# A change to a kernel

A Trainium2 kernel in raw Bass. Each change is traced through the code before it is run; then its result is given, and at the end why.

## The inputs

From the reference program:

~~~python
kernel_name = 'mk_seq_preln_d1_jaxref_r4_d279df'
_drawn_inputs = setup_inputs
def setup_inputs(seed: int=0):
    np.random.seed(seed)
    _w = jnp.asarray
    def _L0_attn_setup():
        import jax, jax.numpy as jnp
        import numpy as np
        N_HEADS = 16
        def _rope_tables(C, d_head):
            i = jnp.arange(d_head // 2, dtype=jnp.float32)
            theta = jnp.power(10000.0, -2.0 * (i - 1.0) / d_head)
            ang = jnp.arange(C, dtype=jnp.float32)[:, None] * theta[None, :]
            return (jnp.cos(ang), jnp.sin(ang))
        def _rotate(t, cos, sin):
            te, to = (t[..., 0::2], t[..., 1::2])
            re = te * cos - to * sin
            ro = te * sin + to * cos
            return jnp.stack([re, ro], axis=-1).reshape(t.shape)
        key = jax.random.key(seed)
        k1, k2, k3 = jax.random.split(key, 3)
        B, C, D = (2, 512, 256)
        x = jax.random.normal(k1, (B, C, D), dtype=jnp.float32)
        Wqkv = jax.random.normal(k2, (D, 3 * D), dtype=jnp.float32) * 0.02
        Wout = jax.random.normal(k3, (D, D), dtype=jnp.float32) * 0.02
        bout = jnp.zeros((D,), dtype=jnp.float32)
        return {'x': x, 'Wqkv': Wqkv, 'Wout': Wout, 'bout': bout}
    _L0_attn_in = _L0_attn_setup()
    def _L0_ffn_setup():
        import jax, jax.numpy as jnp
        import numpy as np
        D_MODEL = 256
        EXPERT_DIM = 128
        N_EXPERTS = 8
        TOP_K = 2
        def _sq_relu(h):
            return jnp.square(jax.nn.relu(h))
        key = jax.random.key(seed)
        ks = jax.random.split(key, 6)
        s = 0.02
        x = jax.random.normal(ks[0], (2, 512, D_MODEL), dtype=jnp.float32)
        Ws1 = jax.random.normal(ks[1], (D_MODEL, EXPERT_DIM), dtype=jnp.float32) * s
        Ws2 = jax.random.normal(ks[2], (EXPERT_DIM, D_MODEL), dtype=jnp.float32) * s
        W1 = jax.random.normal(ks[3], (N_EXPERTS, D_MODEL, EXPERT_DIM), dtype=jnp.float32) * s
        W2 = jax.random.normal(ks[4], (N_EXPERTS, EXPERT_DIM, D_MODEL), dtype=jnp.float32) * s
        Wr = jax.random.normal(ks[5], (D_MODEL, N_EXPERTS), dtype=jnp.float32) * s
        return {'x': x, 'Ws1': Ws1, 'Ws2': Ws2, 'W1': W1, 'W2': W2, 'Wr': Wr}
    _L0_ffn_in = _L0_ffn_setup()
    _d = {'L0_attn_x': _L0_attn_in['x'], 'L0_attn_Wqkv': _L0_attn_in['Wqkv'], 'L0_attn_Wout': _L0_attn_in['Wout'], 'L0_attn_bout': _L0_attn_in['bout'], 'L0_ffn_Ws1': _L0_ffn_in['Ws1'], 'L0_ffn_Ws2': _L0_ffn_in['Ws2'], 'L0_ffn_W1': _L0_ffn_in['W1'], 'L0_ffn_W2': _L0_ffn_in['W2'], 'L0_ffn_Wr': _L0_ffn_in['Wr']}
    _x0 = _d['L0_attn_x']
    _d['L0_attn_x'] = jax.random.normal(jax.random.fold_in(jax.random.key(seed), 1), (8, 1024, 256), dtype=_x0.dtype)
    del _x0
    return _d
def setup_inputs(seed=0):
    import zlib
    import numpy as np
    out = dict(_drawn_inputs(seed))
    spreads = {'L0_attn_bout': (0.0, 0.1)}
    factors = {}
    for name, (base, spread) in spreads.items():
        noise = np.random.default_rng([zlib.crc32(name.encode()), seed]).standard_normal(out[name].shape)
        drawn = base * np.exp(spread * noise) if base else spread * noise
        out[name] = jnp.asarray(drawn.astype(out[name].dtype))
    for name, factor in factors.items():
        out[name] = (out[name] * factor).astype(out[name].dtype)
    return out
~~~

## The kernel

This version passes the check below. Parts that the changes do not touch are left out, as marked.

~~~python
import concourse.bass as bass
from concourse import mybir
from contextlib import ExitStack
import numpy as np
F32 = mybir.dt.float32
BF16 = mybir.dt.bfloat16
I32 = mybir.dt.int32
ALU = mybir.AluOpType
ACT = mybir.ActivationFunctionType
AXIS_X = mybir.AxisListType.X
B, C, D = 8, 1024, 256
H, DH = 16, 16
HG = 4
G = H // HG
P = 128
NB = C // P
KC = D // P
E, F = 8, 128
HALF = C // 2
PARTS, TERMS = 3, 6
# ... lines 21 to 23 left out
RING = 3
CHUNKS = [
# ... lines 26 to 44 left out
PV_AT = {8: (0, 0), 10: (0, 1), 18: (1, 0), 20: (1, 1), 30: (2, 0), 31: (2, 1), 32: (2, 2),
         40: (3, 1), 42: (3, 0), 43: (3, 2), 47: (4, 0), 49: (4, 1)}
PV_LAST = {10, 20, 32, 43, 49}
# ... lines 48 to 73 stand in the diff
    return not (last and (kind == "xt" or kind == "qk" and g == G - 1))
def block(nc, x, w_qkv, w_out, b_out, ws1, ws2, w1, w2, wr, cos_in, sin_in, out):
    x_v = x.rearrange("b (n p) d -> b p n d", p=P)
    out_v = out.rearrange("b (n p) d -> b p n d", p=P)
    scratch = nc.dram_tensor("qk_parts", (2, PARTS, 2, DH * HG, C), BF16, kind="Internal").ap()
    with ExitStack() as ctx:
        def sb(name, shape, dt=F32):
            return ctx.enter_context(nc.sbuf_tensor(name, shape, dt))
        def ps(name, shape):
            return ctx.enter_context(nc.psum_tensor(name, shape, F32))
        def sem(name):
            return ctx.enter_context(nc.semaphore(name))
# ... lines 86 to 92 stand in the diff
        x_mid = sb("x_mid", [P, NB, D])
        y_sb = sb("y_sb", [P, 2, C])
        w_qk = sb("w_qk", [P, KC, G, P])
        swap = sb("swap", [P, P], BF16)
        w_v = sb("w_v", [P, KC, D])
        w_o = sb("w_o", [P, 2, D])
        ws1_sb = sb("ws1_sb", [P, KC, F])
        ws2_sb = sb("ws2_sb", [P, D])
        wr_sb = sb("wr_sb", [P, KC, E])
        cos_sb = sb("cos_sb", [P, C])
        sin_sb = sb("sin_sb", [P, C])
# ... lines 104 to 106 left out
        parts = sb("parts", [P, 2, PARTS, HALF], BF16)
        rest = sb("rest", [P, HALF])
        rot = sb("rot", [P, HALF])
        den = sb("den", [P, 2, NB, HG])
        rden = sb("rden", [P, NB, 2, HG])
        spread = [rest[:, :], rot[:, :]]
        stats = sb("stats", [P, NB, 6])
        mean_var = sb("mean_var", [P, 2, NB, 2])
        rstd = sb("rstd", [P, 2, NB])
# ... lines 116 to 122 stand in the diff
        gap = sb("gap", [P, NB])
        gap_exp = sb("gap_exp", [P, NB])
        weight = sb("weight", [P, NB])
        prob = sb("prob", [P, NB, E])
        routed = sb("routed", [1, 1])
        routed_i = sb("routed_i", [1, 1], I32)
# ... lines 129 to 138 stand in the diff
        stage_free = sem("stage_free")
        x_loaded = sem("x_loaded")
        plain_sent = sem("plain_sent")
        rot_sent = sem("rot_sent")
        stacked = [sem("stacked0"), sem("stacked1")]
        out_sent = sem("out_sent")
        scores_ready = sem("scores_ready")
        exp_done = sem("exp_done")
        masked = sem("masked")
        chunk_used = sem("chunk_used")
        y_ready = sem("y_ready")
        y_taken = sem("y_taken")
        spread_ready = sem("spread_ready")
        den_used = sem("den_used")
        full = {k: sem(f"{k}_full") for k in TILES}
        taken = {k: sem(f"{k}_taken") for k in TILES}
        xn_ready = sem("xn_ready")
        xn2_ready = sem("xn2_ready")
        middle_ready = sem("middle_ready")
        low_ready = sem("low_ready")
        x_acc_used = sem("x_acc_used")
        x_copied = sem("x_copied")
        gap_ready = sem("gap_ready")
        gap_exped = sem("gap_exped")
        weight_ready = sem("weight_ready")
        hidden_ready = sem("hidden_ready")
# ... lines 165 to 171 stand in the diff
        def at1(b, per, k):
# ... lines 173 to 178 stand in the diff
        @program.sync
        def _(sp):
            sp.dma_start(stage, w_qkv.rearrange("(k p) n -> p k n", p=P)[:, :, 0:2 * D]).then_inc(loaded, 16)
            sp.dma_start(x_in[:, :, :], x_v[0]).then_inc(x_loaded, 16)
            sp.dma_start(w_v[:, :, :], w_qkv.rearrange("(k p) n -> p k n", p=P)[:, :, 2 * D:3 * D]).then_inc(loaded, 16)
            sp.dma_start(cos_sb[:, :], cos_in).then_inc(loaded, 16)
            sp.dma_start(sin_sb[:, :], sin_in).then_inc(loaded, 16)
            wo_v = w_out.rearrange("(p a j d) n -> a j d p n", p=2, a=2, j=HG)
            for a in range(2):
                for j in range(HG):
                    sp.dma_start(w_o[32 * j + DH * a:32 * j + DH * (a + 1), :, :], wo_v[a, j]).then_inc(loaded, 16)
            sp.dma_start(bias[:, :], b_out.rearrange("(a n) -> a n", a=1).to_broadcast([P, D])).then_inc(loaded, 16)
            sp.dma_start(ws1_sb[:, :, :], ws1.rearrange("(k p) f -> p k f", p=P)).then_inc(loaded, 16)
            sp.dma_start(ws2_sb[:, :], ws2).then_inc(loaded, 16)
            sp.dma_start(wr_sb[:, :, :], wr.rearrange("(k p) e -> p k e", p=P)).then_inc(loaded, 16)
            def send_parts(b, g, outs=None):
                parity = g % 2
                if not (isinstance(b, int) and b == 0 and g == 0):
                    sp.wait_ge(stacked[1 - parity], at(b, 2 * 12 * 16, (g + parity) // 2 * 12 * 16))
                    sp.sem_inc(held["sp"], 1)
                for half in range(2):
                    for kind, sent in ((0, plain_sent), (1, rot_sent)):
                        sp.wait_ge(low_ready, at(b, 16, 4 * g + 2 * half + kind + 1))
                        sp.sem_inc(held["sp"], 1)
                        sp.dma_start(scratch[kind, :, :, :, half * HALF:(half + 1) * HALF].rearrange("c s r t -> (s r) c t"),
                                     parts[:, kind, :, :]).then_inc(sent, 16)
                    if outs is not None:
                        send_out(outs, half)
                if not (isinstance(b, int) and b == 0 and g < 2):
                    sp.wait_ge(scores_ready, at(b, G * NSTEP, (g - 1) * NSTEP))
                    sp.sem_inc(held["sp"], 1)
                for kind, sent in ((0, plain_sent), (1, rot_sent)):
                    sp.wait_ge(sent, at(b, 8 * 16, 2 * 16 * (g + 1)))
                    sp.sem_inc(held["sp"], 1)
                    src = scratch[kind].rearrange("c s (d h) t -> c s d (h t)", h=HG)
                    for side_no, runs in ((0, [(0, 1), (0, 1), (0, 1), (1, 1), (1, 1), (2, 1)]),
                                          (1, [(0, 3), (0, 2), (0, 1)])):
                        row = 0
                        if side_no == 0:
                            for part, copies in ((0, 3), (1, 2), (2, 1)):
# ... lines 219 to 221 left out
                                sp.dma_start(stack[row:row + copies * DH, parity, kind, 0, :], s).then_inc(stacked[parity], 16)
                                row += copies * DH
                        else:
                            for first, n in runs:
                                sp.dma_start(stack[row:row + n * DH, parity, kind, 1, :],
                                             src[0:n, 1]).then_inc(stacked[parity], 16)
                                row += n * DH
            def batch(b, first, last):
                for g in range(G):
# ... lines 231 to 234 left out
                    if g == 1 and not last:
                        sp.wait_ge(x_copied, at(b, 1, 1))
                        sp.sem_inc(held["sp"], 1)
                        sp.dma_start(x_in[:, :, :], x_v[b + 1]).then_inc(x_loaded, 16)
                if not first:
# ... lines 240 to 248 stand in the diff
            with sp.Fori(1, B - 1) as b:
                batch(b, False, False)
            batch(B - 1, False, True)
            for g in range(G):
                send_out(B - 1, g)
            sp.wait_ge(out_sent, at1(B, 16 * G, 0))
        @program.gpsimd
        def _(pool):
            nc.gpsimd.memset(ones[:, :], 1.0).then_inc(consts, 1)
            nc.gpsimd.memset(ident[:, :], 0.0).then_inc(consts, 1)
            nc.gpsimd.memset(swap[:, :], 0.0).then_inc(consts, 1)
# ... lines 260 to 268 left out
            def mask(b, g, c):
                for j in range(HG):
                    step = LAST_STEP[c] - (HG - 1 - j if c < 4 else 1 - j // 2)
                    pool.wait_ge(exp_done, at(b, G * NSTEP, g * NSTEP + step + 1))
# ... lines 273 to 328 left out
        def _(act):
# ... lines 330 to 335 left out
            def act_step(b, first, g, s, step):
                n = g * NSTEP + s
                act.wait_ge(scores_ready, at(b, G * NSTEP, n + 1))
                src = score_tile(n)
# ... lines 340 to 365 left out
        def _(pe):
            pe.wait_ge(loaded, 16 * LOADS)
            pe.wait_ge(consts, 7)
            def scores_step(b, first, g, s, step):
# ... lines 370 to 372 left out
                elif not first:
                    user = max(m for m in range(G * NSTEP) if m % RING == n)
                    pe.wait_ge(exp_done, at(b - 1, G * NSTEP, user + 1))
# ... lines 376 to 378 left out
                if step[0] == "den":
                    _, j, i = step
                    for half in range(2):
                        mm = nc.tensor.matmul(tile[:, half * HALF:(half + 1) * HALF], q[:, j, i * P:(i + 1) * P],
                                              k[:, j, half * HALF:(half + 1) * HALF], start=True, stop=True)
                else:
                    _, c, j = step
                    for h in ((j,) if c < 4 else (j, j + 1)):
                        for bank, col, i, q0, n in CHUNKS[c]:
                            col += (bank + h - j) * HALF
                            mm = nc.tensor.matmul(tile[:, col:col + n], k[:, h, i * P:(i + 1) * P], q[:, h, q0:q0 + n],
                                                  start=True, stop=True)
                mm.then_inc(scores_ready, 1)
            def heads_step(b, first, g, s):
                c, piece = PV_AT[s]
                bank, col, i, q0, n = CHUNKS[c][piece]
                col += bank * HALF
                if s in Y_FIRST and not (first and g == 0 and Y_FIRST[s] == 0):
                    pe.wait_ge(y_taken, at(b, 2 * G, 2 * g + Y_FIRST[s]))
                if g == 0:
                    pe.wait_ge(taken["v"], at(b, 4, i // 2 + 1))
                if c in MASKS:
                    done = sum(m for k, m in MASKS.items() if k <= c)
                    pe.wait_ge(masked, at(b, G * MASKS_UNIT, g * MASKS_UNIT + done))
                else:
                    pe.wait_ge(exp_done, at(b, G * NSTEP, g * NSTEP + LAST_STEP[c] + 1))
                o0 = q0 % HALF
                for j in range(HG):
                    h = g * HG + j
                    mm = nc.tensor.matmul(y_ps[32 * j:32 * j + 32, o0:o0 + n], v_sb[:, i, h, :, :],
                                          probs[:, (5 * g + c) % 2, j, col:col + n], start=s in Y_FIRST, stop=s in Y_LAST,
                                          tile_position=(0, 32 * j), skip_group_check=True)
                if s in PV_LAST:
                    mm.then_inc(chunk_used, 1)
                elif s in Y_LAST:
                    mm.then_inc(y_ready, 1)
            def v_tile(b, t, i):
                for k in range(KC):
                    mm = nc.tensor.matmul(side[:, i * D:(i + 1) * D], xnt[:, k, (2 * t + i) * P:(2 * t + i + 1) * P],
# ... lines 418 to 464 stand in the diff
                    for k in range(KC):
                        mm = nc.tensor.matmul(side[0:E, :], wr_sb[:, k, :], xn2t[:, k, cols], start=k == 0, stop=k == KC - 1)
                elif t < 4:
                    pe.sem_inc(held["pe"], 1)
                    for i in range(NB // 2):
                        mm = nc.tensor.transpose(side[:, i * E:(i + 1) * E], logits_t[:, i * P:(i + 1) * P], ident[0:E, 0:E])
                else:
# ... lines 472 to 487 stand in the diff
                pe.wait_ge(routed_ready, at(b, 1, 1))
                pe.sem_inc(held["pe"], 1)
                count = pe.value_load(routed_i[0:1, 0:1], min_val=0, max_val=C)
                with pe.If(count > 0):
                    with pe.Fori(0, E) as e:
                        base = at1(b, TILES["gen"], 0) + e * 12
                        pe.wait_ge(expert_loaded, at(b, 32 * E, 32) + e * 32)
                        pe.sem_inc(held["pe"], 1)
                        for pair in range(4):
                            pe.wait_ge(gate_ready, at(b, 4 * E, pair + 1) + e * 4)
                            pe.wait_ge(taken["gen"], base + 3 * pair)
                            for i in range(2):
                                mm = nc.tensor.transpose(side[:, i * P:(i + 1) * P], gate[:, i * P:(i + 1) * P], ident[:, :])
                            mm.then_inc(full["gen"], 1)
                            pe.wait_ge(taken["gen"], base + (3 * pair + 1))
                            for k in range(KC):
                                mm = nc.tensor.matmul(side[:, 0:2 * P], w1_now[:, k, :], xn2t[:, k, 2 * pair * P:2 * (pair + 1) * P],
                                                      start=k == 0, stop=k == KC - 1)
                            mm.then_inc(full["gen"], 1)
                            pe.wait_ge(taken["gen"], base + (3 * pair + 2))
                            for i in range(2):
                                mm = nc.tensor.matmul(side[:, i * D:(i + 1) * D], hidden[:, i * P:(i + 1) * P], w2_now[:, :],
                                                      start=True, stop=True)
                            mm.then_inc(full["gen"], 1)
                with pe.Else():
                    pe.sem_inc(full["gen"], TILES["gen"])
            def tile_of(b, g, kind, t):
                if kind == "qk":
                    return (b, 4 * (g + 1) + t) if g < G - 1 else (b + 1, t)
                if kind in ("norm", "acc"):
                    pair = PAIR_OF[g]
                    return b - pair, TILES[kind] // 2 * pair + t
                return (b if kind == "v" else b + 1 if kind == "xt" else b - 1), t
            def side_step(b, first, last, g, s, before):
# ... lines 522 to 528 left out
                if not second:
                    for k0, b0, n0 in before:
                        pe.wait_ge(taken[k0], (at1 if k0 in ("ffn", "gen") else at)(b0, TILES[k0], n0 + 1))
# ... lines 532 to 548 left out
            def batch(b, first, last):
                before = [("qk", b, 3)] + ([] if first else [("ffn", b - 2, TILES["ffn"] - 1)])
                for g in range(G):
                    parity = g % 2
                    pe.wait_ge(stacked[parity], at(b, 2 * 12 * 16, (g // 2 + 1) * 12 * 16))
                    for s, step in enumerate(STEPS):
# ... lines 555 to 558 left out
                        if (g, s) == BRANCH and not first:
                            for k0, b0, n0 in before:
                                pe.wait_ge(taken[k0], at(b0, TILES[k0], n0 + 1))
                            experts(b - 1)
# ... lines 563 to 608 stand in the diff
                dve.drain()
            def inverse_root(n, var, result):
                v, a, y = (r[:, 0:n] for r in root)
                nc.vector.tensor_scalar(v, var, EPS, None, ALU.add)
                settle()
                nc.vector.tensor_scalar(a.bitcast(I32), v.bitcast(I32), 1, None, ALU.logical_shift_right)
                settle()
                nc.vector.tensor_scalar(y.bitcast(I32), a.bitcast(I32), -1.0, float(0x5f3759df), ALU.mult, ALU.add)
                settle()
                for i in range(3):
                    nc.vector.scalar_tensor_tensor(a, y, -0.5, y, ALU.mult, ALU.mult)
                    settle()
                    nc.vector.tensor_tensor(a, a, v, ALU.mult)
# ... lines 622 to 630 stand in the diff
                settle()
                inverse_root(NB, mean_var[:, which, :, 1], rstd[:, which, :])
# ... lines 633 to 639 stand in the diff
                if t == 0 and not first:
# ... lines 641 to 658 stand in the diff
                if low_before is not None:
                    dve.wait_ge(low_ready, low_before)
                nc.vector.tensor_tensor(rest[:, :], src, parts[:, kind, 0, :], ALU.subtract)
# ... lines 662 to 680 stand in the diff
                    split(1, rot[:, :], None)
                    middle(1)
            def reciprocals(b, g):
                dve.wait_ge(exp_done, at(b, G * NSTEP, (g + 1) * NSTEP))
# ... lines 685 to 695 left out
            def take_y(b, g, t):
                if t == 0:
                    dve.wait_ge(y_ready, at(b, G, g + 1))
                else:
                    dve.wait_ge(chunk_used, at(b, 5 * G, 5 * (g + 1)))
                y = y_sb[:, g // 2, (1 - t) * HALF:(2 - t) * HALF]
                if g % 2 == 0:
                    nc.vector.tensor_copy(y, y_ps[:, :]).then_inc(y_taken, 1)
# ... lines 704 to 730 stand in the diff
                elif t in (1, 3):
                    blocks = slice(t // 2 * NB // 2, (t // 2 + 1) * NB // 2)
                    nc.vector.tensor_copy(logits[:, blocks, :], side[:, 0:NB // 2 * E].rearrange("p (i e) -> p i e", e=E)
                                          ).then_inc(taken["route"], 1)
                else:
                    nc.vector.tensor_reduce(routed[:, :], side[0:1, 0:NB], AXIS_X, ALU.add).then_inc(taken["route"], 1)
                    settle()
                    nc.vector.tensor_copy(routed_i[:, :], routed[:, :]).then_inc(routed_ready, 1)
                if t == 3:
                    settle()
                    for i in range(NB):
                        nc.vector.max(top[:, i, :], logits[:, i, :])
                    settle()
                    nc.vector.tensor_tensor(gap[:, :], top[:, :, 1], top[:, :, 0], ALU.subtract).then_inc(gap_ready, 1)
            def route(b):
                dve.wait_ge(gap_exped, at(b, 1, 1))
                nc.vector.tensor_scalar(weight[:, :], gap_exp[:, :], 1.0, None, ALU.add)
                settle()
# ... lines 749 to 766 stand in the diff
                count = dve.value_load(routed_i[0:1, 0:1], min_val=0, max_val=C)
                with dve.If(count > 0):
                    for i in range(NB):
                        nc.vector.tensor_scalar(prob[:, i, :], logits[:, i, :], top[:, i, 0:1], weight[:, i:i + 1],
                                                ALU.is_equal, ALU.mult)
                    settle()
                    with dve.Fori(0, E) as e:
                        base = at(b, TILES["gen"], 0) + e * 12
                        for pair in range(4):
                            for i in range(2):
                                last = nc.vector.tensor_copy(gate[:, i * P:(i + 1) * P],
                                                             prob[:, 2 * pair + i, bass.ds(e, 1)].to_broadcast([P, P]))
                            last.then_inc(gate_ready, 1)
                            settle()
                            dve.wait_ge(full["gen"], base + (3 * pair + 1))
# ... lines 782 to 794 stand in the diff
                    dve.sem_inc(taken["gen"], TILES["gen"])
                    dve.sem_inc(gate_ready, 4 * E)
                settle()
            def batch(b, first, last):
                for g in range(G):
                    b0, g0 = (b, g - 1) if g else (b - 1, G - 1)
                    for s in range(NSTEP):
# ... lines 802 to 804 left out
                        if kind == "norm" and t == 0:
                            if g == 2:
                                reciprocals(b0, g0)
                            spread_reciprocals(at(b, 16, 12 if g == 1 else 16))
# ... lines 809 to 821 stand in the diff
                            v_tile(b, first, t)
                        elif kind == "xt":
                            xt_tile(b + 1, t)
                        elif kind == "qk":
                            b1, g1 = (b, g + 1) if g < G - 1 else (b + 1, 0)
# ... lines 827 to 842 left out
            dve.sem_inc(taken["ffn"], 1)
            dve.sem_inc(taken["gen"], 1)
            dve.wait_ge(loaded, 16 * LOADS)
            for k in range(KC):
                for g in range(G):
                    for a in range(2):
                        src = stage[:, k, a * D + g * HG * DH:a * D + (g + 1) * HG * DH].rearrange("p (h d) -> p d h", d=DH)
                        dst = w_qk[:, k, g, a * HG * DH:(a + 1) * HG * DH].rearrange("p (d h) -> p d h", h=HG)
                        last = nc.vector.tensor_copy(dst, src)
            last.then_inc(weights_ready, 1)
            dve.wait_ge(weights_ready, 1)
# ... lines 854 to 865 stand in the diff
            batch(B - 1, False, True)
            last_b = B - 1
# ... lines 868 to 887 stand in the diff
    i = np.arange(DH // 2, dtype=np.float32)
    theta = np.power(np.float32(10000.0), np.float32(-2.0) * (i - np.float32(1.0)) / np.float32(DH))
    angle = np.arange(C, dtype=np.float32)[None, :] * theta[:, None]
    d = (np.arange(P) % (DH * HG)) // HG
# ... lines 892 to 912 left out
~~~

## The check

Each version is built for the chip and then run in the instruction-level simulator with its race detector on. The run must end, and the outputs must be finite and agree with the reference within bounds. A version can fail by a data race, a semaphore race, a deadlock, NaN or inf, wrong values, a read of memory that it has not written, or a refusal by the build. The simulator fills memory that was never written with NaN and refuses most reads of bytes that still belong to an earlier tile.

## Change 1, to the kernel above

~~~diff
--- before.py
+++ after.py
@@ -48,26 +48,27 @@
 Y_FIRST, Y_LAST = {8: 0, 42: 1}, {40, 49}
 TAKE_Y = 41
 SIDE = [
-    {0: ("v", 0), 2: ("v", 1), 4: ("v", 2), 6: ("v", 3),
-     12: ("qk", 0), 19: ("qk", 1), 22: ("qk", 2), 28: ("qk", 3)},
-    {0: ("qk", 0), 7: ("qk", 1), 11: ("qk", 2), 17: ("qk", 3), 22: ("norm", 0), 24: ("norm", 1),
+    {0: ("v", 0), 4: ("v", 1), 8: ("v", 2), 12: ("v", 3),
+     16: ("qk", 0), 22: ("qk", 1), 26: ("qk", 2), 34: ("qk", 3)},
+    {0: ("qk", 0), 7: ("qk", 1), 11: ("qk", 2), 18: ("qk", 3), 22: ("norm", 0), 24: ("norm", 1),
      26: ("acc", 0), 28: ("acc", 1), 34: ("acc", 2), 36: ("acc", 3)},
-    {0: ("qk", 0), 4: ("t2", 0), 7: ("qk", 1), 9: ("t2", 1), 11: ("qk", 2), 15: ("t2", 2), 17: ("qk", 3),
-     19: ("t2", 3), 21: ("route", 0), 23: ("route", 1), 25: ("route", 2), 27: ("route", 3),
-     29: ("norm", 0), 33: ("norm", 1), 35: ("route", 4), 36: ("acc", 0), 38: ("acc", 1), 41: ("acc", 2),
+    {0: ("qk", 0), 5: ("t2", 0), 7: ("qk", 1), 9: ("t2", 1), 11: ("qk", 2), 15: ("t2", 2), 17: ("qk", 3),
+     19: ("t2", 3), 21: ("route", 0), 24: ("route", 1), 26: ("route", 2), 28: ("route", 3),
+     31: ("norm", 0), 33: ("norm", 1), 35: ("acc", 0), 37: ("acc", 1), 39: ("route", 4), 41: ("acc", 2),
      44: ("acc", 3)},
-    {0: ("xt", 0), 2: ("xt", 1), 4: ("xt", 2), 6: ("xt", 3), 11: ("qk", 0), 14: ("ffn", 0), 16: ("ffn", 1),
-     19: ("qk", 1), 21: ("qk", 2), 24: ("ffn", 2), 27: ("qk", 3), 29: ("ffn", 3), 33: ("ffn", 4),
-     35: ("ffn", 5), 37: ("ffn", 6), 39: ("ffn", 7)},
+    {0: ("xt", 0), 3: ("xt", 1), 6: ("xt", 2), 9: ("xt", 3), 11: ("qk", 0), 16: ("ffn", 0), 18: ("qk", 1),
+     21: ("ffn", 1), 23: ("qk", 2), 27: ("ffn", 2), 29: ("qk", 3), 32: ("ffn", 3), 35: ("ffn", 4),
+     37: ("ffn", 5), 39: ("ffn", 6), 44: ("ffn", 7)},
 ]
 IN_TWO = {("v", 0), ("v", 1), ("v", 2), ("v", 3), ("qk", 0), ("qk", 2)}
+FFN = [("up", 0), ("up", 1), ("down", 0), ("up", 2), ("down", 1), ("up", 3), ("down", 2), ("down", 3)]
 PAIR_OF = {1: 1, 2: 0}
 TILES = {"v": 4, "xt": 4, "qk": 4 * G, "norm": 4, "acc": 8, "t2": 4, "route": 5, "ffn": 8, "gen": 12 * E}
 STATS2 = (1, 44)
-STATS1 = (2, 33)
+STATS1 = {(2, 2): 0, (2, 6): 1, (2, 10): 2, (2, 14): 3, (2, 46): 4}
 COPY = (1, 44)
-GAP = (2, 28)
-BRANCH = (2, 46)
+GAP = (2, 36)
+BRANCH = (3, 12)
 def runs(kind, g, first, last):
     if first and (kind in ("t2", "route", "ffn") or kind in ("norm", "acc") and PAIR_OF[g] == 1):
         return False
@@ -86,7 +87,7 @@
         stack = sb("stack", [P, 2, 2, 2, HG * C], BF16)
         probs = sb("probs", [P, 2, HG, C])
         x_in = sb("x_in", [P, NB, D])
-        xn = sb("xn", [P, 2, D])
+        xn = sb("xn", [P, 2, 2, D])
         xnt = sb("xnt", [P, KC, C])
         v_sb = sb("v_sb", [P, NB, H, 2, DH])
         x_acc = sb("x_acc", [P, NB, D])
@@ -116,7 +117,7 @@
         root = [sb(f"root{i}", [P, NB]) for i in range(3)]
         xn2t = sb("xn2t", [P, KC, C])
         hidden = sb("hidden", [P, 2 * P])
-        hidden2 = sb("hidden2", [P, 2 * P])
+        hidden2 = sb("hidden2", [P, 2, 2 * P])
         logits_t = sb("logits_t", [E, HALF])
         logits = sb("logits", [P, NB, E])
         top = sb("top", [P, NB, 8])
@@ -129,10 +130,9 @@
         gate = sb("gate", [P, 2 * P])
         w1_now = sb("w1_now", [P, KC, F])
         w2_now = sb("w2_now", [P, D])
-        y_out = sb("y_out", [P, 2, D])
         scores = ps("scores", [P, RING, 2 * HALF])
         y_ps = ps("y_ps", [P, HALF])
-        side = ps("side", [P, HALF])
+        side = ps("side", [P, HALF])[:, :]
         loaded = sem("loaded")
         consts = sem("consts")
         weights_ready = sem("weights_ready")
@@ -165,7 +165,7 @@
         routed_ready = sem("routed_ready")
         expert_loaded = sem("expert_loaded")
         gate_ready = sem("gate_ready")
-        y_out_ready = sem("y_out_ready")
+        out_ready = sem("out_ready")
         program = ctx.enter_context(nc.Block())
         LOADS = 16
         held = {e: sem(f"held_{e}") for e in ("sp", "pool", "pe", "dve")}
@@ -173,6 +173,9 @@
             return b * per + k + 1
         def score_tile(n):
             return scores[:, n % RING, :]
+        def bank(n):
+            n %= 2 * RING
+            return scores[:, n // 2, n % 2 * HALF:(n % 2 + 1) * HALF]
         def at(b, per, k):
             return b * per + k
         stage = probs[:, 0, 0, 0:KC * 2 * D].rearrange("p (k n) -> p k n", k=KC)
@@ -240,9 +243,9 @@
                     for pair in range(0 if last else 2, G):
                         send_out(b - 1, pair)
             def send_out(b, g):
-                sp.wait_ge(y_out_ready, at(b, G, g + 1))
+                sp.wait_ge(out_ready, at(b, G, g + 1))
                 sp.sem_inc(held["sp"], 1)
-                sp.dma_start(out_v[b][:, 2 * g:2 * g + 2, :], y_out[:, :, :]).then_inc(out_sent, 16)
+                sp.dma_start(out_v[b][:, 2 * g:2 * g + 2, :], x_mid[:, 2 * g:2 * g + 2, :]).then_inc(out_sent, 16)
             sp.sem_inc(out_sent, 1)
             send_parts(0, 0)
             batch(0, True, False)
@@ -418,47 +421,47 @@
                                           w_v[:, k, :], start=k == 0, stop=k == KC - 1)
                 if i == 1:
                     mm.then_inc(full["v"], 1)
-            def xt_tile(b, t):
+            def xt_tile(b, t, side=side):
                 pe.wait_ge(xn_ready, at(b, 4, t + 1))
                 for k in range(KC):
                     for i in range(2):
-                        mm = nc.tensor.transpose(side[:, (2 * k + i) * P:(2 * k + i + 1) * P], xn[:, i, k * P:(k + 1) * P],
+                        mm = nc.tensor.transpose(side[:, (2 * k + i) * P:(2 * k + i + 1) * P], xn[:, t % 2, i, k * P:(k + 1) * P],
                                                  ident[:, :])
                 mm.then_inc(full["xt"], 1)
-            def qk_tile(b, g, t, k):
+            def qk_tile(b, g, t, k, side=side):
                 half = t // 2
                 if t % 2 == 0:
                     if t == 0 and k == 0 and g == 0:
                         pe.wait_ge(taken["xt"], at(b, 4, 4))
-                    mm = nc.tensor.matmul(side[:, :], w_qk[:, k, g, :], xnt[:, k, half * HALF:(half + 1) * HALF],
+                    mm = nc.tensor.matmul(side, w_qk[:, k, g, :], xnt[:, k, half * HALF:(half + 1) * HALF],
                                           start=k == 0, stop=k == KC - 1)
                     if k == 0:
                         return
                 else:
                     pe.wait_ge(low_ready, at(b, 16, 4 * g + t))
                     for i in range(PARTS):
-                        mm = nc.tensor.matmul(side[:, :], swap[:, :], parts[:, 0, i, :], start=i == 0, stop=i == PARTS - 1)
+                        mm = nc.tensor.matmul(side, swap[:, :], parts[:, 0, i, :], start=i == 0, stop=i == PARTS - 1)
                 mm.then_inc(full["qk"], 1)
-            def norm_tile(b, pair, t):
+            def norm_tile(b, pair, t, side=side):
                 pe.wait_ge(spread_ready, at(b, 4, 2 * pair + t + 1))
                 for i in range(NB // 2):
                     mm = nc.tensor.transpose(side[:, i * P:(i + 1) * P], spread[t][:, i * P:(i + 1) * P], ident[:, :])
                 mm.then_inc(full["norm"], 1)
-            def acc_tile(b, pair, t):
+            def acc_tile(b, pair, t, side=side):
                 if t == 0:
                     pe.wait_ge(taken["norm"], at(b, 4, 2 * pair + 2))
                 for i in range(2):
                     mm = nc.tensor.matmul(side[:, i * D:(i + 1) * D], y_sb[:, pair, (2 * t + i) * P:(2 * t + i + 1) * P],
                                           w_o[:, pair, :], start=True, stop=True)
                 mm.then_inc(full["acc"], 1)
-            def t2_tile(b, t):
+            def t2_tile(b, t, side=side):
                 pe.wait_ge(xn2_ready, at(b, 4, t + 1))
                 for k in range(KC):
                     for i in range(2):
-                        mm = nc.tensor.transpose(side[:, (2 * k + i) * P:(2 * k + i + 1) * P], xn[:, i, k * P:(k + 1) * P],
+                        mm = nc.tensor.transpose(side[:, (2 * k + i) * P:(2 * k + i + 1) * P], xn[:, t % 2, i, k * P:(k + 1) * P],
                                                  ident[:, :])
                 mm.then_inc(full["t2"], 1)
-            def route_tile(b, t):
+            def route_tile(b, t, side=side):
                 if t < 4 and t % 2 == 0:
                     cols = slice(t // 2 * HALF, (t // 2 + 1) * HALF)
                     pe.wait_ge(taken["t2"], at(b, 4, t + 2))
@@ -472,16 +475,16 @@
                     pe.wait_ge(weight_ready, at(b, 1, 1))
                     mm = nc.tensor.matmul(side[:, 0:NB], ones[:, :], weight[:, :], start=True, stop=True)
                 mm.then_inc(full["route"], 1)
-            def ffn_tile(b, t):
-                pair = t // 2
-                if t % 2 == 0:
+            def ffn_tile(b, t, side=side):
+                what, pair = FFN[t]
+                if what == "up":
                     for k in range(KC):
                         mm = nc.tensor.matmul(side[:, 0:2 * P], ws1_sb[:, k, :], xn2t[:, k, 2 * pair * P:2 * (pair + 1) * P],
                                               start=k == 0, stop=k == KC - 1)
                 else:
                     pe.wait_ge(hidden_ready, at(b, 4, pair + 1))
                     for i in range(2):
-                        mm = nc.tensor.matmul(side[:, i * D:(i + 1) * D], hidden2[:, i * P:(i + 1) * P], ws2_sb[:, :],
+                        mm = nc.tensor.matmul(side[:, i * D:(i + 1) * D], hidden2[:, pair % 2, i * P:(i + 1) * P], ws2_sb[:, :],
                                               start=True, stop=True)
                 mm.then_inc(full["ffn"], 1)
             def experts(b):
@@ -563,46 +566,31 @@
                             before = before + [("gen", b - 1, TILES["gen"] - 1)]
             pe.wait_ge(weights_ready, 1)
             for t in range(4):
-                if t:
-                    pe.wait_ge(taken["xt"], t)
-                xt_tile(0, t)
-            pe.wait_ge(taken["xt"], 4)
+                xt_tile(0, t, bank(t))
             for t in range(4):
-                if t:
-                    pe.wait_ge(taken["qk"], t)
                 for k in range(KC if t % 2 == 0 else 1):
-                    qk_tile(0, 0, t, k)
+                    qk_tile(0, 0, t, k, bank(4 + t))
             batch(0, True, False)
             with pe.Fori(1, B - 1) as b:
                 batch(b, False, False)
             batch(B - 1, False, True)
             last = B - 1
+            for t in range(2):
+                norm_tile(last, 1, t, bank(t))
+            for t in range(4):
+                acc_tile(last, 1, t, bank(2 + t))
+            for t in range(4):
+                t2_tile(last, t, bank(t))
+            pe.wait_ge(taken["acc"], at(last, 8, 8))
+            for t in range(TILES["route"]):
+                route_tile(last, t, bank(4 + t))
             pe.wait_ge(taken["ffn"], at1(last - 1, TILES["ffn"], TILES["ffn"]))
-            for t in range(2):
-                if t:
-                    pe.wait_ge(taken["norm"], at(last, 4, 3))
-                norm_tile(last, 1, t)
-            for t in range(4):
-                if t:
-                    pe.wait_ge(taken["acc"], at(last, 8, 4 + t))
-                acc_tile(last, 1, t)
-            pe.wait_ge(taken["acc"], at(last, 8, 8))
-            for t in range(4):
-                if t:
-                    pe.wait_ge(taken["t2"], at(last, 4, t))
-                t2_tile(last, t)
-            pe.wait_ge(taken["t2"], at(last, 4, 4))
-            for t in range(TILES["route"]):
-                if t:
-                    pe.wait_ge(taken["route"], at(last, TILES["route"], t))
-                route_tile(last, t)
-            pe.wait_ge(taken["route"], at(last, TILES["route"], TILES["route"]))
             experts(last)
             pe.wait_ge(taken["gen"], at1(last, TILES["gen"], TILES["gen"]))
             for t in range(TILES["ffn"]):
-                if t:
-                    pe.wait_ge(taken["ffn"], at1(last, TILES["ffn"], t))
-                ffn_tile(last, t)
+                if t >= 4:
+                    pe.wait_ge(taken["ffn"], at1(last, TILES["ffn"], t - 3))
+                ffn_tile(last, t, bank(t % 4))
         @program.vector
         def _(dve):
             def settle():
@@ -622,9 +610,10 @@
                     settle()
                     nc.vector.scalar_tensor_tensor(result if i == 2 else y, a, 1.5, y, ALU.add, ALU.mult)
                     settle()
-            def layernorm_stats(src, which):
-                for i in range(NB):
+            def block_stats(src, t):
+                for i in (2 * t, 2 * t + 1):
                     nc.vector.bn_stats(stats[:, i, :], src[:, i, :])
+            def layernorm_stats(which):
                 settle()
                 for i in range(NB):
                     nc.vector.bn_aggr(mean_var[:, which, i, :], stats[:, i, :])
@@ -633,7 +622,7 @@
             def layernorm(src, which, t, ready):
                 for i in range(2):
                     blk = 2 * t + i
-                    last = nc.vector.tensor_scalar(xn[:, i, :], src[:, blk, :], mean_var[:, which, blk, 0:1],
+                    last = nc.vector.tensor_scalar(xn[:, t % 2, i, :], src[:, blk, :], mean_var[:, which, blk, 0:1],
                                                    rstd[:, which, blk:blk + 1], ALU.subtract, ALU.mult)
                 last.then_inc(ready, 1)
             def v_tile(b, first, t):
@@ -641,18 +630,18 @@
                     dve.wait_ge(chunk_used, at(b, 5 * G, 0))
                 dve.wait_ge(full["v"], at(b, 4, t + 1))
                 for a in range(2):
-                    src = side[:, :].rearrange("p (i q a c) -> p i q a c", i=2, a=2, c=HG * DH)[:, :, :, a, :]
+                    src = side.rearrange("p (i q a c) -> p i q a c", i=2, a=2, c=HG * DH)[:, :, :, a, :]
                     for i in range(2):
                         last = nc.vector.tensor_copy(
                             v_sb[:, 2 * t + i, :, a, :].rearrange("p (q a h) d -> p q a h d", a=2, h=HG)[:, :, a],
                             src[:, i].rearrange("p q (h d) -> p q h d", d=DH))
                 last.then_inc(taken["v"], 1)
-            def xt_tile(b, t):
+            def xt_tile(b, t, side=side):
                 dve.wait_ge(full["xt"], at(b, 4, t + 1))
-                nc.vector.tensor_copy(xnt[:, :, 2 * t * P:(2 * t + 2) * P], side[:, :].rearrange("p (k n) -> p k n", k=KC)
+                nc.vector.tensor_copy(xnt[:, :, 2 * t * P:(2 * t + 2) * P], side.rearrange("p (k n) -> p k n", k=KC)
                                       ).then_inc(taken["xt"], 1)
-                if t < 3:
-                    layernorm(x_in, 0, t + 1, xn_ready)
+                if t < 2:
+                    layernorm(x_in, 0, t + 2, xn_ready)
             def split(kind, src, low_before):
                 nc.vector.tensor_copy(parts[:, kind, 0, :], src)
                 settle()
@@ -662,19 +651,19 @@
             def middle(kind):
                 settle()
                 nc.vector.tensor_copy(parts[:, kind, 1, :], rest[:, :]).then_inc(middle_ready, 1)
-            def qk_tile(b, g, t, very_first):
+            def qk_tile(b, g, t, very_first, side=side):
                 half = t // 2
                 cols = slice(half * HALF, (half + 1) * HALF)
                 dve.wait_ge(full["qk"], at(b, 16, 4 * g + t + 1))
                 if not (very_first and half == 0):
                     dve.wait_ge((plain_sent, rot_sent)[t % 2], at(b, 8 * 16, 16 * (2 * g + half)))
                 if t % 2 == 0:
-                    split(0, side[:, :], None if very_first and t == 0 else at(b, 16, 4 * g + t))
-                    nc.vector.tensor_tensor(rot[:, :], side[:, :], cos_sb[:, cols], ALU.mult).then_inc(taken["qk"], 1)
+                    split(0, side, None if very_first and t == 0 else at(b, 16, 4 * g + t))
+                    nc.vector.tensor_tensor(rot[:, :], side, cos_sb[:, cols], ALU.mult).then_inc(taken["qk"], 1)
                     middle(0)
                 else:
                     dve.wait_ge(low_ready, at(b, 16, 4 * g + t))
-                    nc.vector.tensor_tensor(rest[:, :], side[:, :], sin_sb[:, cols], ALU.mult).then_inc(taken["qk"], 1)
+                    nc.vector.tensor_tensor(rest[:, :], side, sin_sb[:, cols], ALU.mult).then_inc(taken["qk"], 1)
                     settle()
                     nc.vector.tensor_tensor(rot[:, :], rot[:, :], rest[:, :], ALU.add)
                     settle()
@@ -704,27 +693,33 @@
                 else:
                     nc.vector.tensor_tensor(y, y_ps[:, :], y, ALU.add).then_inc(y_taken, 1)
                 settle()
-            def norm_tile(b, pair, t):
+            def norm_tile(b, pair, t, side=side):
                 dve.wait_ge(full["norm"], at(b, 4, 2 * pair + t + 1))
                 y = y_sb[:, pair, (1 - t) * HALF:(2 - t) * HALF]
-                nc.vector.tensor_tensor(y, side[:, :], y, ALU.mult).then_inc(taken["norm"], 1)
-            def acc_tile(b, pair, t):
+                nc.vector.tensor_tensor(y, side, y, ALU.mult).then_inc(taken["norm"], 1)
+            def acc_tile(b, pair, t, side=side):
                 if pair == 0 and t == 0:
                     dve.wait_ge(x_copied, at(b, 1, 1))
+                if pair == 1 and t == 0:
+                    dve.wait_ge(out_sent, at1(b, 16 * G, 0))
                 blocks = slice(2 * t, 2 * t + 2)
                 dve.wait_ge(full["acc"], at(b, 8, 4 * pair + t + 1))
-                src = side[:, :].rearrange("p (i d) -> p i d", i=2)
+                src = side.rearrange("p (i d) -> p i d", i=2)
                 into = x_mid if pair else x_acc
                 nc.vector.tensor_tensor(into[:, blocks, :], src, x_acc[:, blocks, :], ALU.add).then_inc(taken["acc"], 1)
-                if pair and t == 3:
-                    dve.drain().then_inc(x_acc_used, 1)
-            def t2_tile(b, t):
+                if pair:
+                    if t == 3:
+                        dve.drain().then_inc(x_acc_used, 1)
+                    else:
+                        settle()
+                    block_stats(x_mid, t)
+            def t2_tile(b, t, side=side):
                 dve.wait_ge(full["t2"], at(b, 4, t + 1))
-                nc.vector.tensor_copy(xn2t[:, :, 2 * t * P:(2 * t + 2) * P], side[:, :].rearrange("p (k n) -> p k n", k=KC)
+                nc.vector.tensor_copy(xn2t[:, :, 2 * t * P:(2 * t + 2) * P], side.rearrange("p (k n) -> p k n", k=KC)
                                       ).then_inc(taken["t2"], 1)
-                if t < 3:
-                    layernorm(x_mid, 1, t + 1, xn2_ready)
-            def route_tile(b, t):
+                if t < 2:
+                    layernorm(x_mid, 1, t + 2, xn2_ready)
+            def route_tile(b, t, side=side):
                 dve.wait_ge(full["route"], at(b, TILES["route"], t + 1))
                 if t in (0, 2):
                     nc.vector.tensor_copy(logits_t[:, :], side[0:E, :]).then_inc(taken["route"], 1)
@@ -749,18 +744,19 @@
                 nc.vector.reciprocal(weight[:, :], weight[:, :])
                 settle()
                 nc.vector.tensor_scalar(weight[:, :], weight[:, :], 1.0, None, ALU.is_ge).then_inc(weight_ready, 1)
-            def ffn_tile(b, t):
-                pair = t // 2
+            def ffn_tile(b, t, side=side):
+                what, pair = FFN[t]
                 dve.wait_ge(full["ffn"], at(b, TILES["ffn"], t + 1))
-                if t % 2 == 0:
-                    nc.vector.tensor_scalar(hidden[:, :], side[:, 0:2 * P], 0.0, None, ALU.max).then_inc(taken["ffn"], 1)
+                if what == "up":
+                    h = hidden2[:, pair % 2, :]
+                    nc.vector.tensor_scalar(h, side[:, 0:2 * P], 0.0, None, ALU.max).then_inc(taken["ffn"], 1)
                     settle()
-                    nc.vector.tensor_tensor(hidden2[:, :], hidden[:, :], hidden[:, :], ALU.mult).then_inc(hidden_ready, 1)
-                else:
-                    dve.wait_ge(out_sent, at1(b, 16 * G, 16 * pair))
-                    nc.vector.tensor_tensor(y_out[:, :, :], side[:, :].rearrange("p (i d) -> p i d", i=2),
-                                            x_mid[:, 2 * pair:2 * pair + 2, :], ALU.add).then_inc(taken["ffn"], 1)
-                    dve.drain().then_inc(y_out_ready, 1)
+                    nc.vector.tensor_tensor(h, h, h, ALU.mult).then_inc(hidden_ready, 1)
+                else:
+                    y = x_mid[:, 2 * pair:2 * pair + 2, :]
+                    nc.vector.tensor_tensor(y, side.rearrange("p (i d) -> p i d", i=2), y, ALU.add
+                                            ).then_inc(taken["ffn"], 1)
+                    dve.drain().then_inc(out_ready, 1)
             def experts(b):
                 dve.wait_ge(routed_ready, at(b, 1, 1))
                 dve.sem_inc(held["dve"], 1)
@@ -782,13 +778,13 @@
                             nc.vector.tensor_copy(gate[:, :], side[:, 0:2 * P]).then_inc(taken["gen"], 1)
                             settle()
                             dve.wait_ge(full["gen"], base + (3 * pair + 2))
-                            nc.vector.scalar_tensor_tensor(hidden2[:, :], side[:, 0:2 * P], 0.0, gate[:, :], ALU.max, ALU.mult)
+                            nc.vector.scalar_tensor_tensor(hidden2[:, 0, :], side[:, 0:2 * P], 0.0, gate[:, :], ALU.max, ALU.mult)
                             settle()
-                            nc.vector.tensor_tensor(hidden[:, :], hidden2[:, :], hidden2[:, :], ALU.mult
+                            nc.vector.tensor_tensor(hidden[:, :], hidden2[:, 0, :], hidden2[:, 0, :], ALU.mult
                                                     ).then_inc(taken["gen"], 1)
                             dve.wait_ge(full["gen"], base + (3 * pair + 3))
                             x = x_mid[:, 2 * pair:2 * pair + 2, :]
-                            nc.vector.tensor_tensor(x, side[:, :].rearrange("p (i d) -> p i d", i=2), x, ALU.add
+                            nc.vector.tensor_tensor(x, side.rearrange("p (i d) -> p i d", i=2), x, ALU.add
                                                     ).then_inc(taken["gen"], 1)
                             settle()
                 with dve.Else():
@@ -809,13 +805,19 @@
                         if s == 25 and g != 2 and not (first and g == 0):
                             reciprocals(b0, g0)
                         if (g, s) == STATS2 and not first:
-                            layernorm_stats(x_mid, 1)
-                            layernorm(x_mid, 1, 0, xn2_ready)
-                        if (g, s) == STATS1 and not last:
-                            dve.wait_ge(x_loaded, at(b, 16, 32))
-                            layernorm_stats(x_in, 0)
-                        if g == 3 and s == 0 and not last:
-                            layernorm(x_in, 0, 0, xn_ready)
+                            layernorm_stats(1)
+                            for t0 in range(2):
+                                layernorm(x_mid, 1, t0, xn2_ready)
+                        if (g, s) in STATS1 and not last:
+                            t0 = STATS1[g, s]
+                            if t0 == 0:
+                                dve.wait_ge(x_loaded, at(b, 16, 32))
+                            if t0 < 4:
+                                block_stats(x_in, t0)
+                            else:
+                                layernorm_stats(0)
+                                for t0 in range(2):
+                                    layernorm(x_in, 0, t0, xn_ready)
                         if s == TAKE_Y:
                             take_y(b, g, 0)
                         if kind == "v":
@@ -854,12 +856,15 @@
             nc.vector.memset(gap[:, :], 0.0).then_inc(stage_free, 1)
             dve.wait_ge(consts, 7)
             dve.wait_ge(x_loaded, 16)
-            layernorm_stats(x_in, 0)
-            layernorm(x_in, 0, 0, xn_ready)
             for t in range(4):
-                xt_tile(0, t)
+                block_stats(x_in, t)
+            layernorm_stats(0)
+            for t in range(2):
+                layernorm(x_in, 0, t, xn_ready)
             for t in range(4):
-                qk_tile(0, 0, t, True)
+                xt_tile(0, t, bank(t))
+            for t in range(4):
+                qk_tile(0, 0, t, True, bank(4 + t))
             batch(0, True, False)
             with dve.Fori(1, B - 1) as b:
                 batch(b, False, False)
@@ -868,20 +873,21 @@
             reciprocals(last_b, G - 1)
             spread_reciprocals(at(last_b, 16, 16))
             for t in range(2):
-                norm_tile(last_b, 1, t)
+                norm_tile(last_b, 1, t, bank(t))
             for t in range(4):
-                acc_tile(last_b, 1, t)
-            layernorm_stats(x_mid, 1)
-            layernorm(x_mid, 1, 0, xn2_ready)
+                acc_tile(last_b, 1, t, bank(2 + t))
+            layernorm_stats(1)
+            for t in range(2):
+                layernorm(x_mid, 1, t, xn2_ready)
             for t in range(4):
-                t2_tile(last_b, t)
+                t2_tile(last_b, t, bank(t))
             for t in range(TILES["route"]):
                 if t == 4:
                     route(last_b)
-                route_tile(last_b, t)
+                route_tile(last_b, t, bank(4 + t))
             experts(last_b)
             for t in range(TILES["ffn"]):
-                ffn_tile(last_b, t)
+                ffn_tile(last_b, t, bank(t % 4))
 _INS = ['L0_attn_x', 'L0_attn_Wqkv', 'L0_attn_Wout', 'L0_attn_bout', 'L0_ffn_Ws1', 'L0_ffn_Ws2', 'L0_ffn_W1',
         'L0_ffn_W2', 'L0_ffn_Wr']
 def rope_tables():
~~~

### Trace

1. The hunks, in order.
 - Tables: `SIDE` is retimed, and `FFN`, `STATS1` (a dict), `GAP` (2,36) and `BRANCH` (3,12) are new or changed.
 - Buffers: `xn` becomes [P,2,2,D], `hidden2` becomes [P,2,256], `y_out` goes, and `side` becomes an AP.
 - `y_out_ready` is renamed `out_ready`. `bank(n)` names six banks of `scores`. The output DMA reads `x_mid`.
 - PE tile functions take `side=side`. xt/t2 read `xn[:, t % 2]`, and ffn follows `FFN`.
 - PE prologue and tail use `bank(...)`, and many `taken` waits go.
 - DVE: `block_stats` is split out, `layernorm` writes two slots, and `acc_tile` waits on `out_sent`. ffn adds into `x_mid`, gen uses `hidden2[:, 0]`, and prologue and tail use banks.

2. Shapes and banks. `scores` is [P,3,1024] fp32, 12 KiB per partition, six banks. With `y_ps` and `side` that makes eight. `bank(5)` is `scores[:, 2, 512:1024]` and `bank(6)` is bank 0, each exactly one 2 KiB bank. `xn` grows by 2 KiB and `hidden2` by 1 KiB, while `y_out` frees 2 KiB, so the net is +1 KiB. DVE and PE may both use these banks, and DVE writes only SBUF here.

3. Can `x_mid` be overwritten while it is being sent? `acc_tile` with pair 1, t 0 waits `out_sent` at `at1(b, 64, 0)` = 64b+1. `sp.sem_inc(out_sent, 1)` gives the 1, and each earlier batch gives 4×16. For b=2 the wait is 129, so both earlier batches are fully sent. `ffn_tile` follows its add with `dve.drain().then_inc(out_ready, 1)`, so the send follows the add. Experts and ffn of one batch touch a pair before its `out_ready`. This place is ordered.

4. Does sending pairs 0 and 1 inside `send_parts` close a cycle? In g=3, down 0 is `ffn` 2 at s=27, between qk 2 and qk 3. SP issues the half-0 parts before `send_out(outs, 0)`, so DVE's qk 2 and 3 find `plain_sent` and `rot_sent` counted. Down 1 is at s=35, after qk 3, and needs `hidden_ready` and the `taken` wait on the side tile before it. No cycle.

5. `xn` slots. DVE writes tiles 0 and 1, then tile t+2 after `full["xt"]` t+1, when PE has transposed slot t%2. Ready counts are 2+2=4 per batch. LN2 starts at (1,44) and its last t2 is at (2,19). LN1 writes the slots at (2,46). They do not meet.

6. `stats` is shared. acc pair 1 fills it at (1,26) to (1,36) and it is aggregated at (1,44). `x_in` fills it at (2,2) to (2,14) and it is aggregated at (2,46) after `settle()`. DVE at (2,2) waits `x_loaded`, which needs `x_copied`. The printed SP waits ahead of that load ask for nothing that DVE makes in g=2. Closed on the printed lines.

7. `BRANCH` at (3,12) falls on the second half of qk 0, which is in `IN_TWO` and starts at 11. Does the expert work enter between k=0 and k=1? Lines 555 to 558, printed before the branch test, are left out, and so is the body of `side_step`. The placement cannot be decided from here and carries no weight.

8. Route and gap: route 3 at 28 gives `gap_ready`, `GAP` is 36, and route 4 is at 39. ACT needs scores only up to that step, so route 4 can be met.

9. Prologue. PE writes banks 0,1,2,3 for xt, then 4,5,0,1 for qk. qk t=0 waits `taken["xt"]` 4, which frees banks 0 and 1 for qk 2 and 3. qk 1 and 3 read `parts` behind `low_ready`, 1 and 3. First scores slot 0 covers banks 0 and 1: PE waits `stacked[0]` 192, whose DMAs follow `low_ready` 4, which follows DVE's `middle(1)` after the read of qk 3. Ordered.

10. Tail, norm and acc. Norm writes banks 0 and 1 after `spread_ready`. DVE gives that after `reciprocals`, which waits for every `exp_done`, so ACT has finished reading `scores`. acc uses banks 2 to 5 after `taken["norm"]`. t2 uses banks 0 to 3 after `xn2_ready`, which comes after all acc reads on DVE.

11. Tail, route. PE first waits `taken["acc"]` at 8(B-1)+8, freeing banks 4 and 5. The tiles use banks 4,5,0,1,2. The removed loop had `if t: pe.wait_ge(taken["route"], at(last, TILES["route"], t))`. That wait protected the bank. Did it also protect data?

12. By hand, t=0: PE waits `taken["t2"]` at 4(B-1)+2, multiplies `wr_sb` by `xn2t[:, k, 0:512]` into bank 4, and increments `full["route"]`. DVE waits for that, then runs `tensor_copy(logits_t[:, :], side[0:E, :]).then_inc(taken["route"], 1)`.
 t=1: PE's branch `elif t < 4:` has only `pe.sem_inc(held["pe"], 1)` and then `nc.tensor.transpose(side[...], logits_t[:, ...], ident[0:E, 0:E])`. The function has no wait here. `held` is an increment and orders nothing. PE therefore reads `logits_t` with no dependency on the DVE copy.

13. Could another wait cover it transitively? The last PE waits before t=1 are `taken["acc"]` and `taken["t2"]` +2. DVE makes both before route 0, since the route 0 copy needs `full["route"]` from the matmul just ahead. They cannot imply the copy. In the batches the serial `before` wait on the previous tile covered this through the single bank, and the tail no longer has it.

14. The same at t=3. t=2 waits `taken["t2"]` +4 and writes bank 0, and t=3 transposes `logits_t` with no wait for DVE's t=2 copy. In the other direction DVE's t=2 copy waits `full["route"]` 3, so the t=1 transpose has ended. t=4 is covered by `weight_ready`.

15. Tail ffn. Tiles use banks t%4, with `taken["ffn"]` t-3 from t=4. Down tiles wait `hidden_ready`. Up 2 on DVE rewrites slot 0 after `full["ffn"]` for index 3, later on PE than down 0 at index 2. Data and banks are both covered here, unlike in route.

16. Weighing: the unordered pair on `logits_t`, a PE read against a DVE write, exists on every schedule at route 1 of the last batch. The stale bytes are finite logits from the batch before, so no NaN or unwritten read would come first. Wrong routing values could follow, but the race detector should meet the pair first. The undecided branch placement ranks below. The forecast is a data race in the tail.

Verdict before the run: it fails with a data race (chance of passing: 4 in 100).

### Result

The version failed with a data race.

~~~text
RaceCondition: Single-core race (core 0)
WRITE(logits_t) without proper synchronization with prior op READ(logits_t) which is PE instruction #6292, but this WRITE is only synchronized with PE instructions through #6285.
Prior Instruction I-6978 :  PE Matmult out=[dt.float32@scores_set+512:[[3072, 128], [1, 8]]] in=[dt.float32@ident_set:[[128, 8], [1, 8]], dt.float32@logits_t_set:[[512, 8], [1, 128]]] start_tensor_calc=True stop_tensor_calc=True is_transpose=True tile_size=(32, 128) tile_position=(0, 0) 
Current Instruction I-8881 : DVE TensorCopy wait:S[route_full]>=36 out=[dt.float32@logits_t_set:[[512, 8], [1, 512]]] in=[dt.float32@scores_set+2048:[[3072, 8], [1, 512]]]  update:S[route_taken]++1
~~~

## Trying a fix

Steps 12 and 14 found it. The message pairs route 0's `logits_t` copy (`route_full` 36, bank 4, offset 2048) with PE I-6978, route 3's transpose (offset 512, bank 1). Both odd transposes need the preceding copy's `taken["route"]`, 36 and 38; only the tail lacks it.

~~~diff
--- before.py
+++ after.py
@@ -584,4 +584,6 @@
             pe.wait_ge(taken["acc"], at(last, 8, 8))
             for t in range(TILES["route"]):
+                if t % 2:
+                    pe.wait_ge(taken["route"], at(last, TILES["route"], t))
                 route_tile(last, t, bank(4 + t))
             pe.wait_ge(taken["ffn"], at1(last - 1, TILES["ffn"], TILES["ffn"]))
~~~

The waits ask for 36 and 38, the counts that DVE's route 0 and route 2 copies bring. Those copies need only the full counts 36 and 38 from PE matmuls already issued, so no cycle arises. Even tiles keep running ahead in separate banks, and no space is added. The failing run had reached the tail, which lowers the risk in the batches. A fault in the tail's experts or ffn could still be hidden. Chance of passing: 88 in 100.

The patched version passed the check.

The pass confirms that waits for 36 and 38 suffice in the simulator; the patched version was not run on a chip. The patch cures the fault. It gives up the unsafe overlap, and tile 2's matmul, which follows tile 1 in PE's order, now also waits for route 0's copy. A wait in PE's `route_tile`, in `elif t < 4:`, would also do. "Even tiles keep running ahead" is false of tile 4, which waits on `weight_ready`, set after route 3's copy.

## Why change 1 failed

The rule comes from the code: `logits_t` is one buffer, written by DVE and read by PE, so each transpose must wait for the copy before it. Before the change, the tail's `pe.wait_ge(taken["route"], at(last, TILES["route"], t))` gave that order while it guarded the single bank. A chip could be harmed too: the Trainium skill's architecture page says engines synchronise only through semaphores, so PE could transpose old logits. Not run.

The trace in hindsight. The forecast was right. Steps 11 to 13 decided it: the dropped `taken["route"]` wait, the branch without a wait, and the proof that `taken["acc"]` and `taken["t2"]` cannot imply the copy. The trace centred on tile 1's read; the message names tile 3's and pairs it with tile 0's copy, where step 14 pairs it with tile 2's; the missing waits are the same. Step 7 rested on left-out lines, and steps 4, 6, 8, 9 and 10 lean partly on left-out callers or bodies; the code that raises `low_ready`, for one, is not printed. The patched version keeps the `BRANCH` placement, the `x_mid` sends and the bank rotation, so in the simulator those doubts are settled for the paths that these inputs run; on a chip they are not run.

To carry over. When tiles that shared one PSUM bank are spread over several and their `taken` waits are removed, check every SBUF buffer passed between the engines, such as `logits_t`, for a remaining wait that orders it, directly or through other waits, since the bank wait may also have ordered that data.
